# A change to a kernel

A Trainium2 kernel in raw Bass. Each change is traced through the code before it is run; then its result is given, and at the end why.

## The inputs

From the reference program:

~~~python
kernel_name = 'mk_seq_preln_d1_jaxref_r8_be3f04'
_drawn_inputs = setup_inputs
def setup_inputs(seed: int=0):
    np.random.seed(seed)
    _w = jnp.asarray
    def _L0_attn_setup():
        import jax, jax.numpy as jnp
        import numpy as np
        D_INNER, DT_RANK, D_STATE = (256, 64, 16)
        B_SZ, L = (2, 128)
        key = jax.random.key(seed)
        ks = jax.random.split(key, 4)
        x = jax.random.normal(ks[0], (B_SZ, L, D_INNER), dtype=jnp.float32)
        W_xproj = jax.random.normal(ks[1], (DT_RANK + 2 * D_STATE, D_INNER), dtype=jnp.float32) * (1.0 / np.sqrt(D_INNER))
        W_dt = jax.random.normal(ks[2], (D_INNER, DT_RANK), dtype=jnp.float32) * (1.0 / np.sqrt(DT_RANK))
        b_dt = jax.random.normal(ks[3], (D_INNER,), dtype=jnp.float32) * 0.01
        A_log = jnp.log(jnp.broadcast_to(jnp.arange(1, D_STATE + 1, dtype=jnp.float32), (D_INNER, D_STATE)))
        D = jnp.ones((D_INNER,), dtype=jnp.float32)
        return {'x': x, 'W_xproj': W_xproj, 'W_dt': W_dt, 'b_dt': b_dt, 'A_log': A_log, 'D': D}
    _L0_attn_in = _L0_attn_setup()
    def _L0_ffn_setup():
        import jax, jax.numpy as jnp
        import numpy as np
        B, S, D_IN, D_OUT, E = (4, 128, 256, 256, 32)
        MASK_DENSITY = 0.3
        THRESH = 0.5
        key = jax.random.key(seed)
        k_x, k_w, k_m, k_r = jax.random.split(key, 4)
        x = jax.random.normal(k_x, (B, S, D_IN), dtype=jnp.float32)
        bound = np.sqrt(1.0 / D_IN) * np.sqrt(3.0)
        weight = jax.random.uniform(k_w, (D_OUT, D_IN), minval=-bound, maxval=bound, dtype=jnp.float32)
        scale = jnp.ones((D_OUT,), dtype=jnp.float32)
        expert_masks = (jax.random.uniform(k_m, (E, D_OUT, D_IN)) < MASK_DENSITY).astype(jnp.float32)
        router_w = 0.01 * jax.random.normal(k_r, (E, D_IN), dtype=jnp.float32)
        return {'x': x, 'weight': weight, 'scale': scale, 'expert_masks': expert_masks, 'router_w': router_w}
    _L0_ffn_in = _L0_ffn_setup()
    _d = {'L0_attn_x': _L0_attn_in['x'], 'L0_attn_W_xproj': _L0_attn_in['W_xproj'], 'L0_attn_W_dt': _L0_attn_in['W_dt'], 'L0_attn_b_dt': _L0_attn_in['b_dt'], 'L0_attn_A_log': _L0_attn_in['A_log'], 'L0_attn_D': _L0_attn_in['D'], 'L0_ffn_weight': _L0_ffn_in['weight'], 'L0_ffn_scale': _L0_ffn_in['scale'], 'L0_ffn_expert_masks': _L0_ffn_in['expert_masks'], 'L0_ffn_router_w': _L0_ffn_in['router_w']}
    _x0 = _d['L0_attn_x']
    _d['L0_attn_x'] = jax.random.normal(jax.random.fold_in(jax.random.key(seed), 1), (2, 1024, 256), dtype=_x0.dtype)
    del _x0
    return _d
def setup_inputs(seed=0):
    import zlib
    import numpy as np
    out = dict(_drawn_inputs(seed))
    spreads = {'L0_attn_D': (1.0, 0.2), 'L0_ffn_scale': (1.0, 0.2)}
    factors = {'L0_attn_b_dt': 8.0}
    for name, (base, spread) in spreads.items():
        noise = np.random.default_rng([zlib.crc32(name.encode()), seed]).standard_normal(out[name].shape)
        drawn = base * np.exp(spread * noise) if base else spread * noise
        out[name] = jnp.asarray(drawn.astype(out[name].dtype))
    for name, factor in factors.items():
        out[name] = (out[name] * factor).astype(out[name].dtype)
    return out
~~~

## The kernel

This version passes the check below. Parts that the changes do not touch are left out, as marked.

~~~python
import concourse.bass as bass
from concourse import mybir
from contextlib import ExitStack
P = 128
B, L, D = 2, 1024, 256
R, N = 64, 16
E = 32
T = B * L
TB = T // P
LB = L // P
DH = D // P
HC = 512
LH = L // HC
M = 64
TILES = 64
# ... lines 16 to 21 left out
HELD = 6
POOL_STATES = (2, 5, 8, 11, 14)
GROUPS = B * DH
TURNS = GROUPS * N
MASK_FROM = N + 4
SPAN = 2 * D + 2 - D
SKIP = 2 * T
EPS = 1e-5
C_ID, C_TRI, C_ONE, C_RE, C_TILE, C_GO, C_TOK, C_END = 0, 128, 256, 384, 416, 480, 992, 1008
def selective_scan_then_routed_ternary_ffn(nc, x, w_xproj, w_dt, b_dt, a_log, d_skip,
                                           weight, scale, masks, router_w, consts, out):
    fp32, fp16, bf16 = mybir.dt.float32, mybir.dt.float16, mybir.dt.bfloat16
    i32 = mybir.dt.int32
    ALU, ACT, AX = mybir.AluOpType, mybir.ActivationFunctionType, mybir.AxisListType
# ... lines 36 to 38 left out
    with ctx:
        def sb(name, shape, dt=fp32):
            return ctx.enter_context(nc.sbuf_tensor(name, shape, dt))
        def sem(name):
            return ctx.enter_context(nc.semaphore(name))
        cst = sb("cst", [P, C_END])
# ... lines 45 to 47 left out
        tri_bf = sb("tri_bf", [P, P], bf16)
        ones_bf = sb("ones_bf", [P, P], bf16)
        pick = sb("pick", [96, E], bf16)
        x_sb = sb("x_sb", [P, TB, D])
        xn = sb("xn", [P, TB, D])
# ... lines 53 to 71 left out
        wqT = sb("wqT", [P, DH, D], fp16)
# ... lines 73 to 77 left out
        ve = sb("ve", [P, TB])
        lnv = sb("lnv", [P, TB])
        r0 = sb("r0", [P, TB])
        rr = sb("rr", [P, TB])
        rt = sb("rt", [P, TB])
        rstd = sb("rstd", [P, TB])
        shift = sb("shift", [P, TB])
# ... lines 85 to 87 left out
        h = h_and_prod[:, 0:HELD * L].rearrange("p (a l) -> p a l", a=HELD)
        b_apart = h_and_prod[:, HELD * L:(HELD + 2) * L].rearrange("p (a l) -> p a l", a=2)
# ... lines 90 to 93 left out
        wT = sb("wT", [P, E, DH, D], fp16)
        flat = "p a l -> p (a l)"
        before = h_and_prod[:, 4 * L:8 * L]
        wx_nat = before[0:96, 1024:1024 + D]
        wd_nat = before[:, 1536:1536 + DH * R].rearrange("p (h r) -> p h r", h=DH)
        early = wT[:, :, :, :].rearrange("p e h o -> p (e h o)").bitcast(fp32)
        zb = early[:, 0:4 * HC].rearrange("p (q c) -> p q c", q=4)
        soft = early[:, 4 * HC:8 * HC].rearrange("p (q c) -> p q c", q=4)
        bc_rest = early[:, 8 * HC:10 * HC].rearrange("p (c n) -> p c n", c=LH)
        bc_mid = early[:, 10 * HC:11 * HC].bitcast(bf16).rearrange("p (c n) -> p c n", c=LH)
        bc_low = early[:, 11 * HC:12 * HC].bitcast(bf16).rearrange("p (c n) -> p c n", c=LH)
# ... lines 105 to 111 stand in the diff
        xsT_tiles = xsT.rearrange("p j b q (s t) -> p j (b q) s t", t=M)
        y_sb = cb[:, 0:2, :].rearrange("p j (q t d) -> p (j q) t d", t=2, d=D)
        high_low = rows[:, :, 0:D].bitcast(fp16)
        x1 = rows[:, :, SPAN:SPAN + D]
        top_w, token = rows[:, :, SPAN - 2], rows[:, :, SPAN - 1]
        mx = sb("mx", [P, TB])
        se = sb("se", [P, TB])
        spare = route[:, 1, L // 2:L]
        first = sb("first", [P, TB])
        oh = spare[:, 0:TB * E // 2].bitcast(bf16).rearrange("p (t e) -> p t e", t=TB)
        incl, base = (spare[:, TB * E // 2 + n * E:TB * E // 2 + (n + 1) * E] for n in range(2))
        pos = sb("pos", [P, TB], i32)
        te_f = route[0:TILES, 0, L // 2:L // 2 + 1]
        te = sb("te", [1, TILES], i32)
        no_token = sb("no_token", [P, 8])
        to_token = sb("to_token", [P, 8], i32)
        zero = wT[:, E - 4:E, :, :].rearrange("p e h o -> p (e h o)").bitcast(fp32)[:, 0:ROW]
        bank = ctx.enter_context(nc.psum_tensor("bank", [P, 8, HC], fp32))
# ... lines 130 to 135 left out
        mask_ps = w_ps[:, 0:DH * D // 2].bitcast(bf16)
# ... lines 137 to 144 left out
        s_cast = sem("constants_cast")
        s_wq = sem("ternary_ready")
        s_wps = sem("weights_transposed")
        s_wsb = sem("weights_evacuated")
        s_w2 = sem("second_layer_weights_evacuated")
# ... lines 150 to 176 left out
        s_sign = sem("weight_signs_ready")
# ... lines 178 to 184 left out
        s_da = sem("decay_ready")
        s_bx = sem("bx_ready")
# ... lines 187 to 192 left out
        s_wt = sem("mask_evacuated")
        s_wm = sem("expert_weights_ready")
        s_wmp = sem("expert_weights_ready_from_gpsimd")
# ... lines 196 to 198 left out
        s_shift = sem("shift_ready")
        s_xn2 = sem("xn2_ready")
        s_xn2v = sem("xn2_ready_from_vector")
        s_hi = sem("high_parts_ready")
        s_lo = sem("low_parts_ready")
# ... lines 204 to 210 stand in the diff
        s_oh = sem("onehot_ready")
        s_inblk = sem("ranks_in_expert_ready")
        s_rank = sem("ranks_ready")
        s_pos = sem("positions_ready")
# ... lines 215 to 234 left out
        s_topw = sem("softmax_weights_ready")
# ... lines 236 to 238 left out
        lanes = slice(R, 96)
        PROMPT = 2
        LAG = 3
        POOLED = TB - 2
# ... lines 243 to 252 stand in the diff
        where = bank[:, rank_bank, :].rearrange("p (t e) -> p t e", e=E)
        cnt, ntile = (bank[:, logit_bank[1], LB * E + n * E:LB * E + (n + 1) * E].bitcast(i32) for n in range(2))
        pos_f = bank[:, logit_bank[1], LB * E + 2 * E:LB * E + 2 * E + TB]
        pool_turns = [k for k in range(TURNS) if k % N in POOL_STATES]
        of_pool = [sum(1 for p in pool_turns if p < k) for k in range(TURNS + 1)]
        of_dve = [k - of_pool[k] for k in range(TURNS + 1)]
# ... lines 259 to 263 left out
        LOGITS_AT = {2 * N + 8 + t: t for t in range(LB)}
        HALF_LOGITS_AT = {3 * N + 8 + t: t for t in range(LB)}
# ... lines 266 to 274 left out
        def _(sp):
# ... lines 276 to 281 left out
            sp.dma_start(scale_bc[:, :], scale.partition_broadcast(P)).then_inc(s_late, 16)
# ... lines 283 to 285 left out
            def load_c(k):
# ... lines 287 to 291 left out
                sp.dma_start(cb[:, k % RING, :], bc_rows[b, N + n, :].partition_broadcast(P)).then_inc(s_c[k % RING], 16)
# ... lines 293 to 344 left out
        def _(pool):
            pool.memset(zero, 0.0).then_inc(s_zero, 1)
            pool.wait_ge(s_cst, 16)
            pool.tensor_tensor(pick[:, :], ident[0:96, 0:32], ident[0:96, 32:64], ALU.add).then_inc(s_pick, 1)
            pool.wait_ge(s_pick, 1)
            pool.tensor_tensor(pick[:, :], pick[:, :], ident[0:96, 64:96], ALU.add).then_inc(s_pick, 1)
            pool.tensor_copy(ident_bf[:, :], ident).then_inc(s_idbf, 1)
            pool.wait_ge(s_late, 16 * LATE)
            pool.tensor_scalar(w_neg[:, :, :], w_nat[:, :, :], -0.25, None, ALU.is_lt).then_inc(s_sign, 1)
            pool.tensor_scalar(w_pos[:, :, :], w_nat[:, :, :], 0.25, None, ALU.is_gt).then_inc(s_sign, 1)
            pool.wait_ge(s_sign, 2)
            pool.tensor_tensor(w_nat[:, :, :], w_pos[:, :, :], w_neg[:, :, :], ALU.subtract).then_inc(s_wq, 1)
            for dh in range(DH):
                pool.tensor_scalar(diag_d[:, dh, :], ident, dsk[:, dh:dh + 1], None, ALU.mult).then_inc(s_diag, 1)
            pool.wait_ge(s_rstd, 2)
            for t in range(POOLED, TB):
                pool.tensor_scalar(xn[:, t, :], x_sb[:, t, :], mv[:, t, 0:1], rstd[:, t:t + 1],
                                   ALU.subtract, ALU.mult).then_inc(s_xnpool, 1)
            def bx(k):
                i, b, dh = of_pool[k], k // (DH * N), k // N % DH
                pool.wait_ge(s_bload[i % 2], 16 * (i // 2 + 1))
                pool.wait_ge(s_u, 2 if k < N else 4 if k < 2 * N else 8)
                pool.tensor_tensor(b_buffer(k), b_buffer(k), u[:, dh, b * L:(b + 1) * L], ALU.mult).then_inc(s_gbx, 1)
            def product(k):
# ... lines 369 to 372 left out
                pool.tensor_tensor(here, here, cb[:, j, :], ALU.mult).then_inc(s_prod, 1)
            def bc_subtract_high(b, c):
                cols = slice(b * L + c * HC, b * L + (c + 1) * HC)
                pool.wait_ge(s_bchi, LH * b + c + 1)
                pool.tensor_tensor(bc_rest[lanes, c, :], xd[lanes, c * HC:(c + 1) * HC], bc3[lanes, cols],
                                   ALU.subtract).then_inc(s_rest, 1)
                pool.wait_ge(s_rest, LH * b + c + 1)
            def bc_subtract_middle(b, c):
                pool.wait_ge(s_bcmid, LH * b + c + 1)
                pool.tensor_tensor(bc_low[lanes, c, :], bc_rest[lanes, c, :], bc_mid[lanes, c, :], ALU.subtract).then_inc(s_bclow, 1)
                pool.wait_ge(s_bclow, LH * b + c + 1)
            pool.wait_ge(s_xnpool, TB - POOLED)
            for c in range(LH):
                bc_subtract_high(0, c)
            pool.wait_ge(s_bx, 1)
            for c in range(LH):
                bc_subtract_middle(0, c)
            for k in range(TURNS):
                if k + 2 in pool_turns:
                    bx(k + 2)
                if k < TURNS - 1:
                    product(k)
                if k in HIGH_AT or k in MIDDLE_AT:
                    pool.wait_ge(s_prod, k + 1)
                if k in HIGH_AT:
                    bc_subtract_high(1, HIGH_AT[k])
                if k in MIDDLE_AT:
# ... lines 400 to 421 stand in the diff
            for q in range(QUADS):
                f = q % 4
                for blk in range(2):
                    pool.wait_ge(s_fin, q * 2 + (blk + 1))
# ... lines 426 to 430 left out
        def _(act):
            act.dma_start(cst[:, :], consts).then_inc(s_cst, 16)
# ... lines 433 to 438 left out
            def rstd_guess(n, blocks):
                act.wait_ge(s_ve, n)
                act.activation(lnv[:, blocks], ve[:, blocks], ACT.Ln).then_inc(s_lnv, 1)
                act.wait_ge(s_lnv, n)
                act.activation(r0[:, blocks], lnv[:, blocks], ACT.Exp, scale=-0.5).then_inc(s_r0, 1)
            def xnT_out(b, q, src):
                act.wait_ge(s_xnps, DH * LH * b + q + 1)
                dh, c = q % DH, q // DH
                act.activation(xnT[:, dh, b * L + c * HC:b * L + (c + 1) * HC], src, ACT.Copy).then_inc(s_xnsb, 1)
            def low_out(b, c, src):
# ... lines 449 to 453 left out
                act.activation(xd[:, c * HC:(c + 1) * HC], src[0:96, :], ACT.Copy).then_inc(s_low, 1)
            def soft_part(m, src):
# ... lines 456 to 465 left out
                act.activation(soft[:, m % 4, :], soft[:, m % 4, :], ACT.Exp, scale=-1.0).then_inc(s_exp, 1)
                act.wait_ge(s_exp, m + 1)
                act.activation(delta_ps[m], soft[:, m % 4, :], ACT.Ln, bias=1.0).then_inc(s_soft, 1)
            def delta_out(m):
# ... lines 470 to 472 left out
                act.activation(delta[:, dh, cols], delta_ps[m], ACT.Copy).then_inc(s_dsb, 1)
            def bc_high(b, c):
                act.wait_ge(s_low, LH * b + c + 1)
                act.activation(bc3[lanes, b * L + c * HC:b * L + (c + 1) * HC], xd[lanes, c * HC:(c + 1) * HC],
                               ACT.Copy).then_inc(s_bchi, 1)
            def bc_middle(b, c):
                act.wait_ge(s_rest, LH * b + c + 1)
                act.activation(bc_mid[lanes, c, :], bc_rest[lanes, c, :], ACT.Copy).then_inc(s_bcmid, 1)
            def bc_move(b, c, part):
                src = (bc_mid, bc_low)[part]
                act.wait_ge((s_bcmid, s_bclow)[part], LH * b + c + 1)
                act.activation(bc3[32 * part:32 * part + 32, b * L + c * HC:b * L + (c + 1) * HC], src[lanes, c, :],
                               ACT.Copy).then_inc(s_bc3, 1)
            rstd_guess(1, slice(0, LB))
            wd_ps, wx_ps = bank[0:R, 6, 0:D], bank[:, 6, D:D + DH * 96]
            act.wait_ge(s_wps, 1)
            act.activation(wxT[:, :, :], wx_ps.rearrange("p (h k) -> p h k", h=DH), ACT.Copy).then_inc(s_wsb, 1)
            act.activation(wdT[:, :], wd_ps, ACT.Copy).then_inc(s_wsb, 1)
# ... lines 491 to 493 left out
            act.activation(a_exp[:, :, :], alog[:, :, :], ACT.Exp).then_inc(s_amul, 1)
            act.wait_ge(s_amul, 1)
            act.activation(a_neg[:, :, :], a_exp[:, :, :], ACT.Copy, scale=-1.0).then_inc(s_a, 1)
            low_out(0, 0, bank[:, 4, :])
            rstd_guess(2, slice(LB, TB))
# ... lines 499 to 504 left out
                              ).then_inc(s_mask[e % 4], 16)
            def mask_out(e):
                act.wait_ge(s_mps, e + 1)
                if e + 4 < E:
# ... lines 509 to 515 stand in the diff
                    to = b_ps[k % 2]
                    if k >= 2:
                        act.wait_ge(s_scan, k - 1)
                else:
                    to = dA[:, k % RING, :]
                    if k >= RING:
                        act.wait_ge(s_scan, k - 3)
                act.activation(to, delta[:, dh, b * L:(b + 1) * L], ACT.Exp, scale=a_neg[:, dh, n:n + 1]).then_inc(s_da, 1)
            def y_out(g, c=None):
                act.wait_ge(s_sum, N * (g + 1) if c is None else TURNS + c)
                cols = slice(0, L) if c is None else slice(c * HC, (c + 1) * HC)
                act.activation(yT[:, g // DH, g % DH, cols], yacc[:, cols], ACT.Copy).then_inc(s_yT, 1)
            act.wait_ge(s_a, 1)
            for c in range(LH):
                act.wait_ge(s_u, c + 1)
                ins = act.activation(dA[:, 0, c * HC:(c + 1) * HC], delta_ps[c], ACT.Exp, scale=a_neg[:, 0, 0:1])
                if c == 0:
                    xnT_out(1, 1, bank[:, xn_bank[1], :])
            ins.then_inc(s_da, 1)
# ... lines 535 to 546 left out
            for k in range(TURNS):
# ... lines 548 to 570 left out
                if k in (N + 2, N + 3):
                    for part in range(2):
                        bc_move(1, k - N - 2, part)
                if k == ROUTER_AT + 1:
                    act.wait_ge(s_wps, 2)
                    act.activation(rwT[:, :, :], rw_ps.rearrange("p (h e) -> p h e", h=DH), ACT.Copy).then_inc(s_w2, 1)
                    act.activation(rw_part[:, :, :], rw_ps.rearrange("p (h e) -> p h e", h=DH), ACT.Copy,
                                   scale=-1.0 / D).then_inc(s_w2, 1)
                if k == CENTRE_AT + 1:
                    act.wait_ge(s_wps, 3)
                    act.activation(rw_mid[:, :, :], rw_mid_ps.rearrange("p (h e) -> p h e", h=DH), ACT.Copy).then_inc(s_w2, 1)
                if k == SIGNS_AT + 1:
                    act.wait_ge(s_wps, 4)
                    act.activation(wqT[:, :, :], r_ps.rearrange("p (h o) -> p h o", h=DH), ACT.Copy).then_inc(s_w2, 1)
            act.activation(ident16[:, :], ident, ACT.Copy).then_inc(s_cast, 1)
            act.activation(tri_bf[:, :], cst[:, C_TRI:C_TRI + P], ACT.Copy).then_inc(s_cast, 1)
            act.activation(ones_bf[:, :], cst[:, C_ONE:C_ONE + P], ACT.Copy).then_inc(s_cast, 1)
            def x1_out(r):
                act.wait_ge(s_yps, r + 1)
                act.activation(x1[:, 2 * r:2 * r + 2, :], bank[:, x1_bank[r], :].rearrange("p (t d) -> p t d", d=D),
                               ACT.Copy).then_inc(s_x1, 1)
            def apply(t):
                act.activation(xn[:, t, :], x1[:, t, :], ACT.Identity, scale=rstd[:, t:t + 1],
                               bias=shift[:, t:t + 1]).then_inc(s_xn2, 1)
# ... lines 595 to 603 stand in the diff
            for r in range(4):
                x1_out(r)
# ... lines 606 to 618 stand in the diff
            high_part(1)
            for r in range(4, 8):
                x1_out(r)
            rstd_guess(4, slice(LB, TB))
            act.wait_ge(s_shift, 2)
            act.wait_ge(s_logit, 2)
            for t in (8, 9):
                apply(t)
# ... lines 627 to 632 stand in the diff
            act.wait_ge(s_xn2, 12)
            act.wait_ge(s_xn2v, 4)
            high_part(3)
            def quad_out(q, j, head=False):
# ... lines 637 to 639 left out
                act.activation(xsT_tiles[:, j, :, 0::2, :], bank[:, j, :].bitcast(fp16).rearrange("p (a s t) -> p a s t", s=2, t=M),
                               ACT.Copy).then_inc(s_tsb, 1)
            act.wait_ge(s_pad, 1)
            for blk in range(2):
                if blk == 0:
                    act.wait_ge(s_tps0, 1)
                    src, done = first_tps, s_tsb0
                else:
                    act.wait_ge(s_tps, 1)
                    src, done = bank[:, 0, :].bitcast(fp16)[:, 4 * P:8 * P], s_tsb
                act.activation(xsT_tiles[:, 0, 4 * blk:4 * blk + 4, 0::2, :], src.rearrange("p (a s t) -> p a s t", s=2, t=M),
                               ACT.Copy).then_inc(done, 1)
# ... lines 652 to 656 left out
        def _(dve):
            step = [0]
            def then_next(ins):
                step[0] += 1
                ins.then_inc(s_dve, 1)
                dve.wait_ge(s_dve, step[0])
            def norm_stats(blocks, src=x_sb, between=None):
                for t in range(blocks.start, blocks.stop):
                    if x_wait and t % 4 == 0:
                        dve.wait_ge(s_x[t // 4], 16)
                    last = dve.bn_stats(st[:, t, :], src[:, t, :])
# ... lines 668 to 670 left out
                for t in range(blocks.start, blocks.stop):
                    last = dve.bn_aggr(mv[:, t, :], st[:, t, :])
                then_next(last)
                dve.tensor_scalar(ve[:, blocks], mv[:, blocks, 1], EPS, None, ALU.add).then_inc(s_ve, 1)
                if between is not None:
                    between(1)
            def norm_apply(n, blocks, done, src=x_sb, apply=None):
# ... lines 678 to 681 left out
                dve.tensor_tensor(rstd[:, blocks], rr[:, blocks], r0[:, blocks], ALU.mult).then_inc(s_rstd, 1)
                dve.wait_ge(s_rstd, n)
                for t in range(blocks.start, blocks.stop if apply is None else apply):
                    dve.tensor_scalar(xn[:, t, :], src[:, t, :], mv[:, t, 0:1], rstd[:, t:t + 1],
                                      ALU.subtract, ALU.mult).then_inc(done, 1)
# ... lines 687 to 706 left out
            def scan(k):
# ... lines 708 to 711 left out
                else:
# ... lines 713 to 718 left out
                    else:
                        dve.wait_ge(s_bready, of_dve[k] - FED + 1)
                    dve.tensor_tensor(bx, rows_of_b, u[:, dh, b * L:(b + 1) * L], ALU.mult).then_inc(s_bx, 1)
                    dve.wait_ge(s_bx, of_dve[k] + 1)
                dve.wait_ge(s_da, k + 1)
                if k >= HELD:
                    dve.wait_ge(s_sum, k - HELD + 1)
                dve.tensor_tensor_scan(h[:, k % HELD, :], decays, bx, 0.0, ALU.mult, ALU.add).then_inc(s_scan, 1)
            dve.wait_ge(s_u, 2)
            for k in range(TURNS):
                if k % N == 0 and k:
                    dve.wait_ge(s_u, 4 if k == N else 8)
# ... lines 731 to 734 left out
            last = TURNS - 1
            dve.wait_ge(s_crow, 1)
            dve.wait_ge(s_scan, TURNS)
            for c in range(LH):
                cols = slice(c * HC, (c + 1) * HC)
                dve.tensor_tensor(h[:, last % HELD, cols], h[:, last % HELD, cols], b_ps[(last + 1) % 2][:, cols],
                                  ALU.mult).then_inc(s_last, 1)
            def stats(half, first):
                for t in range(half * LB + first * 4, half * LB + first * 4 + 4):
                    if t % 2 == 0:
                        dve.wait_ge(s_x1, t // 2 + 1)
                    last = dve.bn_stats(st[:, t, :], x1[:, t, :])
                if first == 0:
                    return
                then_next(last)
                for t in range(half * LB, half * LB + LB):
                    last = dve.bn_aggr(mv[:, t, :], st[:, t, :])
                then_next(last)
                blocks = slice(half * LB, half * LB + LB)
                dve.tensor_scalar(ve[:, blocks], mv[:, blocks, 1], EPS, None, ALU.add).then_inc(s_ve, 1)
            def rstd_and_shift(half):
                blocks = slice(half * LB, half * LB + LB)
                dve.wait_ge(s_r0, half + 3)
                then_next(dve.tensor_tensor(rr[:, blocks], r0[:, blocks], r0[:, blocks], ALU.mult))
                then_next(dve.tensor_tensor(rt[:, blocks], rr[:, blocks], ve[:, blocks], ALU.mult))
                then_next(dve.tensor_scalar(rr[:, blocks], rt[:, blocks], -0.5, 1.5, ALU.mult, ALU.add))
                dve.tensor_tensor(rstd[:, blocks], rr[:, blocks], r0[:, blocks], ALU.mult).then_inc(s_rstd, 1)
                dve.wait_ge(s_rstd, half + 3)
                dve.scalar_tensor_tensor(shift[:, blocks], mv[:, blocks, 0], -1.0, rstd[:, blocks],
                                         ALU.mult, ALU.mult).then_inc(s_shift, 1)
            from_end = cst[:, C_RE:C_RE + E].unsqueeze(1).to_broadcast([P, LB, E])
            def largest(half):
                t = slice(half * LB, (half + 1) * LB)
                dve.wait_ge(s_logit, half + 1)
                then_next(dve.tensor_reduce(mx[:, t], diff[half], AX.X, ALU.max))
                dve.tensor_tensor(diff[half], diff[half], mx[:, t].unsqueeze(2).to_broadcast([P, LB, E]), ALU.subtract).then_inc(s_diff, 1)
            def one_hot(half):
                t = slice(half * LB, (half + 1) * LB)
                dve.wait_ge(s_diff, half + 1)
# ... lines 774 to 822 stand in the diff
            dve.tensor_reduce(te_f, past, AX.X, ALU.add).then_inc(s_tcol, 1)
            dve.wait_ge(s_trow, 1)
# ... lines 825 to 834 stand in the diff
                dve.wait_ge(s_xs2 if s == 2 and sent is None else s_xs[s // 2], times)
                if sent is not None:
                    dve.wait_ge(s_out[f], sent)
                dve.tensor_scalar(no_token[:, here], rows_of[:, :, SPAN - 1], 0.0, float(SKIP), ALU.is_equal, ALU.mult).then_inc(s_none, 1)
                dve.wait_ge(s_mm, q + 1)
                dve.tensor_tensor(y_sb[:, f, :, :], bank[:, 2 + f, :].rearrange("p (t d) -> p t d", t=2),
                                  scale_bc[:, :].unsqueeze(1).to_broadcast([P, 2, D]), ALU.mult).then_inc(s_ysb, 1)
                dve.wait_ge(s_none, q + 1)
                dve.scalar_tensor_tensor(to_token[:, here], no_token[:, here], -1.0, rows_of[:, :, SPAN - 1],
                                         ALU.add, ALU.add).then_inc(s_to, 1)
                dve.wait_ge(s_ysb, q + 1)
                dve.wait_ge(s_to, q + 1)
                for blk in range(2):
                    dve.scalar_tensor_tensor(y_sb[:, f, blk, :], y_sb[:, f, blk, :], rows_of[:, blk, SPAN - 2:SPAN - 1],
                                             rows_of[:, blk, SPAN:SPAN + D], ALU.mult, ALU.add).then_inc(s_fin, 1)
            def finish_first():
                dve.wait_ge(s_rest0, 16)
                for blk in range(2):
                    one, here = xs_sb[:, 0, blk, :], slice(blk, blk + 1)
                    no = dve.tensor_scalar(no_token[:, here], one[:, SPAN - 1:SPAN], 0.0, float(SKIP), ALU.is_equal, ALU.mult)
                    if blk == 0:
                        then_next(no)
# ... lines 857 to 870 left out
                    dve.scalar_tensor_tensor(y_sb[:, 0, blk, :], y_sb[:, 0, blk, :], one[:, SPAN - 2:SPAN - 1],
                                             one[:, SPAN:SPAN + D], ALU.mult, ALU.add).then_inc(s_fin, 1)
# ... lines 873 to 879 left out
        def _(pe):
# ... lines 881 to 885 left out
            for dh in range(DH):
                mm = pe.transpose(wd_ps[:, dh * P:(dh + 1) * P], wd_nat[:, dh, :], ident)
            mm.then_inc(s_wps, 1)
            def turn_xn(b, q, dst):
                dh, c = q % DH, q // DH
                for t in range(4):
# ... lines 892 to 896 left out
                    mm = pe.transpose(dst[:, t * P:(t + 1) * P], xn[:, blk, dh * P:(dh + 1) * P], ident)
                mm.then_inc(s_xnps, 1)
            def project(b, c, dst):
                cols = slice(b * L + c * HC, b * L + (c + 1) * HC)
                pe.wait_ge(s_xnsb, DH * LH * b + DH * (c + 1))
                for dh in range(DH):
                    mm = pe.matmul(dst[0:96, :], wxT[:, dh, :], xnT[:, dh, cols], start=(dh == 0), stop=(dh == DH - 1))
# ... lines 904 to 930 left out
            def b_rows(k):
# ... lines 932 to 934 left out
                for c in range(LH):
                    cols = slice(b * L + c * HC, b * L + (c + 1) * HC)
                    mm = pe.matmul(b_ps[k % 2][:, c * HC:(c + 1) * HC], pick[:, n:n + 1].to_broadcast([96, P]),
                                   bc3[:, cols], start=True, stop=True)
                mm.then_inc(s_bready, 1)
            def turn_signs(dst):
                for ic in range(DH):
                    for oc in range(DH):
                        mm = pe.transpose(dst[:, ic * D + oc * P:ic * D + (oc + 1) * P],
                                          w_nat[:, oc, ic * P:(ic + 1) * P], ident)
                mm.then_inc(s_wps, 1)
            def turn_mask(e, j, times):
                pe.wait_ge(s_mask[j], times)
                pe.wait_ge(s_wt, e)
                for ic in range(DH):
                    for oc in range(DH):
                        mm = pe.transpose(mask_ps[:, ic * D + oc * P:ic * D + (oc + 1) * P],
                                          mask_upper[:, j, oc, ic * P:(ic + 1) * P], ident_bf[:, :])
                mm.then_inc(s_mps, 1)
            def skip_and_residual(g, t):
# ... lines 955 to 958 left out
                pe.matmul(cols, x_sb[:, b * LB + t, dh * P:(dh + 1) * P], ident,
                          start=False, stop=False, skip_group_check=True)
            def sums(k, j, first=False, last=False, apart=False):
                if k < TURNS - 1:
                    pe.wait_ge(s_prod, k + 1)
                for c in range(LH):
                    if k == TURNS - 1:
                        pe.wait_ge(s_last, c + 1)
                    mm = pe.matmul(yacc[:, c * HC:(c + 1) * HC], ident, h[:, j, c * HC:(c + 1) * HC],
                                   start=first, stop=last, skip_group_check=True)
                    if apart and c == 0:
                        mm.then_inc(s_sum, 1)
                mm.then_inc(s_sum, 1)
# ... lines 972 to 976 left out
            def logits(half, t, dh, first):
                return pe.matmul(bank[:, logit_bank[half], t * E:(t + 1) * E], yT[:, half, dh, t * P:(t + 1) * P],
                                 rw_mid[:, dh, :], start=first, stop=(dh == DH - 1), skip_group_check=True)
            def last_c_row():
                k = TURNS - 1
                pe.wait_ge(s_scan, k)
                for c in range(LH):
                    cols = slice(L + c * HC, L + (c + 1) * HC)
# ... lines 985 to 990 stand in the diff
                    last_c_row()
                if k + 1 == 2 * N:
                    pe.wait_ge(s_bc3, 4 * LH)
                if k + 1 == FED + 1:
                    pe.wait_ge(s_bc3, 2 * LH)
                if FED <= k + 1 < TURNS and k + 1 not in pool_turns:
                    b_rows(k + 1)
                if k >= N and n == LAG:
# ... lines 999 to 1006 stand in the diff
                    pe.wait_ge(s_xnsb, 2 * DH * LH)
                prepare(k)
                if k == ROUTER_AT:
                    pe.wait_ge(s_dsb, B * DH * LH)
                    pe.wait_ge(s_u, B * DH * LH)
                    for dh in range(DH):
                        mm = pe.transpose(rw_ps[:, E * dh:E * dh + E], rw_nat[:, dh * P:(dh + 1) * P], ident[0:E, 0:E])
                    mm.then_inc(s_wps, 1)
                if k == CENTRE_AT:
                    pe.wait_ge(s_w2, 2)
                    for dh in range(DH):
                        here = rw_mid_ps[:, E * dh:E * dh + E]
                        pe.matmul(here, ident, rwT[:, dh, :], start=True, stop=False)
                        pe.matmul(here, cst[:, C_ONE:C_ONE + P], rw_part[:, 0, :], start=False, stop=False)
                        mm = pe.matmul(here, cst[:, C_ONE:C_ONE + P], rw_part[:, 1, :], start=False, stop=True)
                    mm.then_inc(s_wps, 1)
                if k == SIGNS_AT:
                    pe.wait_ge(s_w2, 3)
                    pe.wait_ge(s_wq, 1)
                    turn_signs(r_ps)
                if k in LOGITS_AT:
                    pe.wait_ge(s_w2, 4)
                    for dh in range(DH):
                        mm = logits(0, LOGITS_AT[k], dh, first=(dh == 0))
                    if LOGITS_AT[k] == LB - 1:
                        mm.then_inc(s_logit, 1)
                if k in HALF_LOGITS_AT:
                    pe.wait_ge(s_wt, E)
                    pe.wait_ge(s_yT, GROUPS - 1)
                    logits(1, HALF_LOGITS_AT[k], 0, first=(HALF_LOGITS_AT[k] == 0))
                if 0 <= k - MASK_FROM < E:
                    turn_mask(k - MASK_FROM, k % 4, 16 * ((k - MASK_FROM) // 4 + 1))
            def turn_x1(r):
                for t in range(2):
                    for dh in range(DH):
                        blk = 2 * r + t
# ... lines 1043 to 1075 stand in the diff
            pe.wait_ge(s_te, 1)
            pe.wait_ge(s_scat0, 16 * NEARLY)
            keep_clock(16, bank[:, 5, :])
            def loaded(s, head):
                return (s_xs1 if s == 1 else s_xs2 if s == 2 else s_xs[s // 2]) if head else s_xs[s // 2]
            def turn(q, s, times, head=False, early=False):
# ... lines 1082 to 1087 left out
                for blk in range(2):
                    for part in range(4):
                        at = (4 * blk + part) * P
                        mm = pe.transpose(tps[:, at:at + P], parts[:, blk, part * P:(part + 1) * P], ident16[:, :])
                mm.then_inc(s_tps, 1)
# ... lines 1093 to 1097 left out
            def multiply(q, f, experts, head=False):
# ... lines 1099 to 1101 left out
                for tile in range(4):
                    blk, odd = tile // 2, tile % 2
                    for part in range(4):
                        mm = pe.matmul(bank[:, 2 + f, blk * D:(blk + 1) * D],
                                       xsT[:, f % 2, blk, part, odd * M:odd * M + P],
                                       wT[:, bass.ds(experts[tile], 1), part % 2, :].rearrange("p e o -> p (e o)"),
                                       start=(odd == 0 and part == 0), stop=(odd == 1 and part == 3))
                mm.then_inc(s_mm, 1)
            experts = [experts_of(q) for q in range(2)]
            def turn_first(blk):
# ... lines 1112 to 1114 left out
                for part in range(4):
                    mm = pe.transpose(dst[:, part * P:(part + 1) * P], parts[:, part * P:(part + 1) * P], ident16[:, :])
                mm.then_inc(s_tps0 if blk == 0 else s_tps, 1)
            def multiply_first(blk):
                pe.wait_ge(s_tsb0 if blk == 0 else s_tsb, 1)
                dst = first_y if blk == 0 else bank[:, 2, D:2 * D]
                for odd in range(2):
                    for part in range(4):
                        mm = pe.matmul(dst, xsT[:, 0, blk, part, odd * M:odd * M + P],
# ... lines 1124 to 1133 stand in the diff
            experts[0] = experts_of(2)
            multiply(1, 1, experts[1], head=True)
            experts[1] = experts_of(3)
            turn(2, 2, 16, head=True)
            for s in range(3, 8):
# ... lines 1139 to 1148 left out
def _constants():
# ... lines 1150 to 1155 left out
    c[:, C_TILE:C_TILE + TILES] = np.arange(TILES)
    c[:, C_GO:C_GO + E * TB] = np.arange(E * TB) % TB > 0
    c[:, C_TOK:C_TOK + TB] = 1 + np.arange(P)[:, None] + P * np.arange(TB)
# ... lines 1159 to 1174 left out
~~~

## The check

Each version is built for the chip and then run in the instruction-level simulator with its race detector on. The run must end, and the outputs must be finite and agree with the reference within bounds. A version can fail by a data race, a semaphore race, a deadlock, NaN or inf, wrong values, a read of memory that it has not written, or a refusal by the build. The simulator fills memory that was never written with NaN and refuses most reads of bytes that still belong to an earlier tile. The race detector takes semaphore waits and drains, with what follows from them, as order. Queue order serves between TensorE's matmuls and transposes, except in the row-tile case below; on another engine it does not order a compute instruction's write after an earlier compute instruction's read, whatever the distance. It also counts as data races, when nothing orders them, two engines on one PSUM bank and 32-partition quadrant, reads included; two matmuls from different row tiles of one tiling mode into one bank and quadrant; and two Pool instructions in which different Q7 cores both read or both write the same 16 partitions, the cores being counted from each operand's start partition. A wait on an engine's compute instruction covers its earlier compute instructions. Most reads of SBUF or PSUM bytes last written under another tensor's name are refused, padding included.

## Change 1, to the kernel above

~~~diff
--- before.py
+++ after.py
@@ -105,7 +105,6 @@
         w_neg, w_pos = (early[:, n * HC:(n + 1) * HC].rearrange("p (h i) -> p h i", h=DH) for n in range(12, 14))
         after = dA[:, :, :].rearrange(flat)
         ex = after[:, 0:TB * E].rearrange("p (t e) -> p t e", t=TB)
-        upto = after[:, 2 * TB * E:3 * TB * E]
         past = after[0:TILES, TB * E:TB * E + E]
         xsT = xn[:, :, :].rearrange("p t d -> p (t d)")[:, 0:2 * 2 * 4 * 3 * M // 2].bitcast(fp16).rearrange(
             "p (j b q t) -> p j b q t", j=2, b=2, q=4)
@@ -204,7 +203,9 @@
         s_lov = sem("low_parts_ready_from_vector")
         s_logit = sem("logits_ready")
         s_diff = sem("diff_ready")
-        s_diffs = sem("scaled_diff_ready")
+        s_count = sem("counts_ready")
+        s_words = sem("signs_in_psum")
+        s_tok = sem("token_numbers_ready")
         s_tcol = sem("tile_experts_in_a_column")
         s_trow = sem("tile_experts_in_a_row")
         s_ex = sem("exp_ready")
@@ -243,10 +244,15 @@
         FED, AHEAD = 2, 3
         Q4 = TB // 4
         NEARLY = TB - 2
-        x1_bank = (2, 3, 4, 5, 5, 2, 3, 0)
+        x1_bank = (2, 3, 4, 5, 2, 3, 0, 1)
         logit_bank = (6, 7)
-        upto_bank, rank_bank, te_bank = 6, 4, 5
-        sign_ps = bank[:, 1, :]
+        rank_bank, te_bank = 4, 5
+        count_ps = bank[:, te_bank, TILES:TILES + E]
+        POOL_EXPERTS = 8
+        def as_words(halves):
+            return halves.bitcast(i32)
+        signs = wqT[:, :, :].rearrange("p h o -> p (h o)")
+        sign_ps = bank[:, 6, 0:DH * D // 2]
         first_tps, first_y = bank[:, 6, 0:D].bitcast(fp16), bank[:, 7, 0:D]
         diff, cand = ([bank[:, logit_bank[half], n * LB * E:(n + 1) * LB * E].rearrange("p (t e) -> p t e", e=E)
                        for half in range(B)] for n in range(2))
@@ -400,22 +406,23 @@
                     bc_subtract_middle(1, MIDDLE_AT[k])
             pool.wait_ge(s_wt, E)
             pool.wait_ge(s_w2, 4)
-            mine = wT[:, E - 8:E, :, :].rearrange("p e h o -> p e (h o)")
-            pool.tensor_tensor(mine, mine, wqT[:, :, :].rearrange("p h o -> p (h o)").unsqueeze(1).to_broadcast([P, 8, DH * D]),
-                               ALU.mult).then_inc(s_wmp, 1)
-            for q in range(Q4 // 2):
-                pool.wait_ge(s_hi, q + 1)
-                pool.tensor_tensor(high_low[:, 4 * q:4 * q + 4, D:2 * D], xn[:, 4 * q:4 * q + 4, :],
-                                   high_low[:, 4 * q:4 * q + 4, 0:D], ALU.subtract).then_inc(s_lo, 1)
-            pool.wait_ge(s_lo, Q4 // 2)
+            mine = wT[:, E - POOL_EXPERTS:E, :, :].rearrange("p e h o -> p e (h o)")
+            pool.tensor_tensor(mine, mine, signs.unsqueeze(1).to_broadcast([P, POOL_EXPERTS, DH * D]), ALU.mult).then_inc(s_wmp, 1)
+            pool.wait_ge(s_bx, of_dve[TURNS])
+            pool.wait_ge(s_da, TURNS)
+            pool.tensor_copy(token, cst[:, C_TOK:C_TOK + TB]).then_inc(s_tok, 1)
+            pool.wait_ge(s_hi, 1)
+            pool.tensor_tensor(high_low[:, 0:4, D:2 * D], xn[:, 0:4, :], high_low[:, 0:4, 0:D], ALU.subtract).then_inc(s_lo, 1)
+            pool.wait_ge(s_tok, 1)
+            pool.wait_ge(s_lo, 1)
             pool.wait_ge(s_zeroed, 16 * BLOCKS)
             for t in range(TB):
                 if t == 0 or t == PROMPT:
                     pool.wait_ge(s_pos, 1 if t == 0 else 2)
                 if t % LB == 0:
                     pool.wait_ge(s_topw, t // LB + 1)
-                if t >= LB and t % 4 == 0:
-                    pool.wait_ge(s_lov, t // 4 - Q4 // 2 + 1)
+                if t and t % 4 == 0:
+                    pool.wait_ge(s_lov, t // 4)
                 pool.indirect_dma_start(xs, bass.IndirectOffsetOnAxis(ap=pos[:, t:t + 1], axis=0),
                                         rows[:, t, :], None).then_inc(s_scat0 if t < NEARLY else s_scat, 16)
             pool.memset(xsT_tiles[:, :, :, 1, :].rearrange("p j a t -> p (j a) t"), 0.0).then_inc(s_pad, 1)
@@ -509,7 +516,8 @@
                     load_mask(e + 4)
                 if e == E - 4:
                     act.wait_ge(s_zeroed, 16 * BLOCKS)
-                act.activation(wT[:, e, :, :].rearrange("p h o -> p (h o)"), mask_ps, ACT.Copy).then_inc(s_wt, 1)
+                act.activation(wT[:, e, :, :].rearrange("p h o -> p (h o)"), mask_ps, ACT.Copy,
+                               scale=-1.0 if e < E - POOL_EXPERTS else 1.0).then_inc(s_wt, 1)
             def decay(k):
                 b, dh, n = k // (DH * N), k // N % DH, k % N
                 if k in pool_turns:
@@ -595,9 +603,13 @@
             def high_part(q):
                 act.activation(high_low[:, 4 * q:4 * q + 4, 0:D], xn[:, 4 * q:4 * q + 4, :], ACT.Copy).then_inc(s_hi, 1)
             def exp_of(half):
-                t = slice(half * LB, (half + 1) * LB)
-                act.wait_ge(s_diffs, half + 1)
-                act.activation(ex[:, t, :], ex[:, t, :], ACT.Exp).then_inc(s_ex, 1)
+                act.wait_ge(s_oh, half + 1)
+                act.wait_ge(s_shift, half + 1)
+                for t in range(LB):
+                    at = half * LB + t
+                    ins = act.activation(ex[:, at, :], diff[half][:, t, :], ACT.Exp, scale=rstd[:, at:at + 1],
+                                         accum_out=se[:, at:at + 1])
+                ins.then_inc(s_ex, 1)
             act.wait_ge(s_bx, of_dve[TURNS])
             if pool_turns:
                 act.wait_ge(s_gbx, len(pool_turns))
@@ -606,13 +618,13 @@
             for c in range(LH):
                 y_out(GROUPS - 1, c)
             rstd_guess(3, slice(0, LB))
-            exp_of(0)
             act.wait_ge(s_shift, 1)
             act.wait_ge(s_logit, 1)
             for t in range(4):
                 apply(t)
             act.wait_ge(s_xn2, 4)
             high_part(0)
+            exp_of(0)
             for t in range(4, 8):
                 apply(t)
             act.wait_ge(s_xn2, 8)
@@ -627,6 +639,7 @@
             act.wait_ge(s_xn2, 10)
             act.wait_ge(s_xn2v, 2)
             high_part(2)
+            act.wait_ge(s_pos, 2)
             exp_of(1)
             for t in (14, 15):
                 apply(t)
@@ -774,49 +787,44 @@
                 then_next(dve.scalar_tensor_tensor(cand[half], diff[half], 0.0, from_end, ALU.is_equal, ALU.mult))
                 then_next(dve.tensor_reduce(first[:, t], cand[half], AX.X, ALU.max))
                 dve.tensor_tensor(oh[:, t, :], cand[half], first[:, t].unsqueeze(2).to_broadcast([P, LB, E]), ALU.is_equal).then_inc(s_oh, 1)
-            def scaled(half):
-                t = slice(half * LB, (half + 1) * LB)
-                dve.tensor_tensor(ex[:, t, :], diff[half], rstd[:, t].unsqueeze(2).to_broadcast([P, LB, E]),
-                                  ALU.mult).then_inc(s_diffs, 1)
             def weights(half):
                 t = slice(half * LB, (half + 1) * LB)
                 dve.wait_ge(s_ex, half + 1)
-                then_next(dve.tensor_reduce(se[:, t], ex[:, t, :], AX.X, ALU.add))
-                dve.reciprocal(top_w[:, t], se[:, t])
-                dve.tensor_copy(token[:, t], cst[:, C_TOK + half * LB:C_TOK + (half + 1) * LB]).then_inc(s_topw, 1)
+                dve.reciprocal(top_w[:, t], se[:, t]).then_inc(s_topw, 1)
             largest(0)
             one_hot(0)
             stats(0, 0)
             stats(0, 1)
             rstd_and_shift(0)
-            scaled(0)
             largest(1)
             one_hot(1)
-            weights(0)
-            dve.wait_ge(s_rank, 1)
-            then_next(dve.tensor_tensor_scan(upto, cst[:, C_GO:C_GO + E * TB], bank[:, upto_bank, :], 0.0, ALU.mult, ALU.add))
-            then_next(dve.tensor_scalar(cnt, upto[:, TB - 1::TB], float(M - 1), None, ALU.add))
+            dve.wait_ge(s_count, 1)
+            then_next(dve.tensor_scalar(cnt, count_ps, float(M - 1), None, ALU.add))
             then_next(dve.tensor_scalar(ntile, cnt, M.bit_length() - 1, None, ALU.arith_shift_right))
             then_next(dve.tensor_tensor_scan(incl, cst[:, C_ONE:C_ONE + E], ntile, 0.0, ALU.mult, ALU.add))
             then_next(dve.tensor_tensor(base, incl, ntile, ALU.subtract))
+            def low_part(q):
+                dve.wait_ge(s_hi, q + 1)
+                dve.tensor_tensor(high_low[:, 4 * q:4 * q + 4, D:2 * D], xn[:, 4 * q:4 * q + 4, :],
+                                  high_low[:, 4 * q:4 * q + 4, 0:D], ALU.subtract).then_inc(s_lov, 1)
+            dve.wait_ge(s_rank, 1)
             for t in (slice(0, PROMPT), slice(PROMPT, TB)):
-                then_next(dve.tensor_tensor(where[:, t, :], where[:, t, :], upto.rearrange("p (e t) -> p t e", e=E)[:, t, :], ALU.add))
                 then_next(dve.scalar_tensor_tensor(where[:, t, :], base.unsqueeze(1).to_broadcast([P, t.stop - t.start, E]),
                                                    float(M), where[:, t, :], ALU.mult, ALU.add))
                 then_next(dve.tensor_tensor(where[:, t, :], where[:, t, :], oh[:, t, :], ALU.mult))
                 then_next(dve.tensor_reduce(pos_f[:, t], where[:, t, :], AX.X, ALU.add))
                 dve.tensor_copy(pos[:, t], pos_f[:, t]).then_inc(s_pos, 1)
+                if t.start == 0:
+                    weights(0)
+            low_part(1)
             stats(1, 0)
             stats(1, 1)
             rstd_and_shift(1)
             for t in range(LB + 2, LB + 6):
                 dve.tensor_scalar(xn[:, t, :], x1[:, t, :], mv[:, t, 0:1], rstd[:, t:t + 1],
                                   ALU.subtract, ALU.mult).then_inc(s_xn2v, 1)
-            scaled(1)
             for q in range(Q4 // 2, Q4):
-                dve.wait_ge(s_hi, q + 1)
-                dve.tensor_tensor(high_low[:, 4 * q:4 * q + 4, D:2 * D], xn[:, 4 * q:4 * q + 4, :],
-                                  high_low[:, 4 * q:4 * q + 4, 0:D], ALU.subtract).then_inc(s_lov, 1)
+                low_part(q)
                 if q == Q4 // 2:
                     weights(1)
             then_next(dve.tensor_scalar(past, incl[0:TILES, :], cst[0:TILES, C_TOK:C_TOK + 1], None, ALU.is_lt))
@@ -825,10 +833,12 @@
             dve.tensor_scalar(te[:, :], bank[0:1, te_bank, 0:TILES], float(E - 1), None, ALU.min).then_inc(s_te, 1)
             dve.wait_ge(s_wt, E)
             dve.wait_ge(s_w2, 4)
-            dve.wait_ge(s_wps, 5)
-            for e in range(0, E - 8, 8):
-                eight = wT[:, e:e + 8, :, :].rearrange("p e h o -> p e (h o)")
-                dve.tensor_tensor(eight, eight, sign_ps.unsqueeze(1).to_broadcast([P, 8, DH * D]), ALU.mult).then_inc(s_wm, 1)
+            dve.tensor_tensor(as_words(sign_ps), as_words(signs), as_words(signs), ALU.bitwise_and).then_inc(s_words, 1)
+            dve.wait_ge(s_words, 1)
+            for e in range(0, E - POOL_EXPERTS, 8):
+                eight = as_words(wT[:, e:e + 8, :, :].rearrange("p e h o -> p e (h o)"))
+                dve.tensor_tensor(eight, eight, as_words(sign_ps).unsqueeze(1).to_broadcast([P, 8, DH * D // 2]),
+                                  ALU.bitwise_and).then_inc(s_wm, 1)
             def finish(q, s, times, sent=None):
                 f, rows_of = s % 4, xs_sb[:, s // 2, 2 * (s % 2):2 * (s % 2) + 2, :]
                 here = slice(2 * f, 2 * f + 2)
@@ -985,6 +995,9 @@
                     mm = pe.matmul(b_ps[(k + 1) % 2][:, c * HC:(c + 1) * HC], pick[:, N + k % N:N + k % N + 1].to_broadcast([96, P]),
                                    bc3[:, cols], start=True, stop=True)
                 mm.then_inc(s_crow, 1)
+            def SUMS_AT(k):
+                done = max(0, k - LAG if k <= TURNS - 3 else k - LAG + 1)
+                return range(done, max(0, k + 1 - LAG if k < TURNS - 3 else k + 2 - LAG))
             for k in range(TURNS):
                 g, n = k // N, k % N
                 if k == TURNS - 1:
@@ -999,8 +1012,8 @@
                     pe.wait_ge(s_yT, g)
                 if k == LAG:
                     pe.wait_ge(s_dsb, 2)
-                if k >= LAG:
-                    sums(k - LAG, (k - LAG) % HELD, first=(n == LAG), last=(n == LAG - 1))
+                for j in SUMS_AT(k):
+                    sums(j, j % HELD, first=(j % N == 0), last=(j % N == N - 1))
                 if RING <= n < RING + LB:
                     skip_and_residual(g, n - RING)
                 if k == 1:
@@ -1043,33 +1056,44 @@
                         mm = pe.transpose(bank[:, x1_bank[r], t * D + dh * P:t * D + (dh + 1) * P],
                                           yT[:, blk // LB, dh, (blk % LB) * P:(blk % LB + 1) * P], ident)
                 mm.then_inc(s_yps, 1)
-            sums(TURNS - 3, (TURNS - 3) % HELD)
             pe.wait_ge(s_scan, TURNS)
             turn_x1(0)
             turn_x1(1)
+            sums(TURNS - 2, (TURNS - 2) % HELD)
             pe.wait_ge(s_last, LH)
             turn_x1(2)
             turn_x1(3)
-            sums(TURNS - 2, (TURNS - 2) % HELD)
             sums(TURNS - 1, (TURNS - 1) % HELD, last=True, apart=True)
             for c in range(LH):
                 pe.wait_ge(s_yT, GROUPS + c)
                 for t in range(4 * c, 4 * c + 4):
                     mm = logits(1, t, 1, first=False)
             mm.then_inc(s_logit, 1)
+            def ranks(half):
+                blocks = range(half * LB, (half + 1) * LB)
+                pe.wait_ge(s_oh, half + 1)
+                for t in blocks:
+                    mm = pe.matmul(count_ps, ones_bf[:, :], oh[:, t, :], start=(t == 0), stop=(t == TB - 1),
+                                   skip_group_check=True)
+                if half:
+                    mm.then_inc(s_count, 1)
+                pe.matmul(bank[:, rank_bank, half * LB * E:(half + 1) * LB * E], tri_bf[:, :],
+                          oh[:, blocks.start:blocks.stop, :].rearrange("p t e -> p (t e)"), start=(half == 0), stop=False,
+                          skip_group_check=True)
+                for t in blocks:
+                    mm = pe.matmul(bank[:, rank_bank, t * E:TB * E], ones_bf[:, :], oh[:, t:t + 1, :].to_broadcast([P, TB - t, E]),
+                                   start=False, stop=(t == TB - 1), skip_group_check=True)
+                if half:
+                    mm.then_inc(s_rank, 1)
             pe.wait_ge(s_x1, 4)
+            pe.wait_ge(s_cast, 3)
+            ranks(0)
             for r in range(4, 8):
                 turn_x1(r)
+            ranks(1)
             def keep_clock(n, dst):
                 for _ in range(n):
                     pe.matmul(dst, ident16[:, :], wqT[:, :, :].rearrange("p h o -> p (h o)"), start=True, stop=True)
-            pe.wait_ge(s_oh, 2)
-            pe.wait_ge(s_cast, 3)
-            oh_f = oh[:, :, :].rearrange("p t e -> p (t e)")
-            pe.matmul(bank[:, upto_bank, :].rearrange("p (e t) -> p e t", e=E), ones_bf[:, :], oh[:, :, :].rearrange("p t e -> p e t"),
-                      start=True, stop=True)
-            pe.matmul(bank[:, rank_bank, :], tri_bf[:, :], oh_f, start=True, stop=True).then_inc(s_rank, 1)
-            turn_signs(sign_ps)
             pe.wait_ge(s_x1, 8)
             pe.wait_ge(s_tcol, 1)
             pe.matmul(bank[0:1, te_bank, 0:TILES], te_f, ident[0:TILES, 0:TILES], start=True, stop=True).then_inc(s_trow, 1)
@@ -1124,10 +1148,10 @@
                                        wT[:, bass.ds(experts[0][2 * blk + odd], 1), part % 2, :].rearrange("p e o -> p (e o)"),
                                        start=(odd == 0 and part == 0), stop=(odd == 1 and part == 3))
                 mm.then_inc(s_mm0 if blk == 0 else s_mm, 1)
+            pe.wait_ge(s_wm, (E - POOL_EXPERTS) // 8)
+            pe.wait_ge(s_wmp, 1)
             for blk in range(2):
                 turn_first(blk)
-            pe.wait_ge(s_wm, E // 8 - 1)
-            pe.wait_ge(s_wmp, 1)
             multiply_first(0)
             turn(1, 1, 16, head=True, early=True)
             multiply_first(1)
~~~

### Trace

1. The hunks, in order.
 - `upto` view of `dA` is dropped.
 - Semaphores: `s_diffs` goes; `s_count`, `s_words`, `s_tok` come.
 - `x1_bank` becomes (2,3,4,5,2,3,0,1). `count_ps` is bank 5 columns 64:96. `sign_ps` moves from bank 1 to bank 6 columns 0:256. `signs`, `as_words` and `POOL_EXPERTS` are new.
 - Pool: writes `token`, keeps only low part 0, and the scatter waits on `s_lov` change.
 - `mask_out`: scale -1.0 for experts 0..23.
 - `exp_of`: reads `diff` in PSUM, with `accum_out` into `se`; its place in ACT's order moves, and `s_pos` 2 is waited for before half 1.
 - DVE: `scaled` goes, `weights` shrinks, counts replace the scan, `low_part` comes, expert weights use AND.
 - PE: `SUMS_AT`, the tail of sums, `ranks`, and the `s_wm`/`s_wmp` waits before `turn_first`.

2. Does AND give mask times sign? Signs are +1, -1, 0 in fp16: 0x3C00, 0xBC00, 0x0000. A mask of 1 scaled by -1 is 0xBC00. AND gives 0x3C00, 0xBC00, 0. A mask of 0 becomes 0x0000 or 0x8000; AND gives ±0. All are right, and packing two halves per i32 word keeps them apart. The Trainium skill's raw-bit mode says AND is exact on the 32-bit lane. Experts 24..31 keep scale 1.0 and Pool's multiply.
 Legality: the PSUM write is 4-byte, and the loop's instruction has one PSUM input, `sign_ps`. Shapes are [P,256] for `sign_ps` and [P,8,256] for the rest. `dve.wait_ge(s_words, 1)` orders the read after the write.

3. Is bank 6 free for `sign_ps`? It held `diff[0]` and `cand[0]`. ACT's `exp_of(0)` is the last reader, and DVE passes `dve.wait_ge(s_ex, half + 1)` in both `weights` calls before the write. The old `upto` matmul into bank 6 is gone. PE's next use is `first_tps`, now behind `pe.wait_ge(s_wm, (E - POOL_EXPERTS) // 8)`, which is 3; the loop over e = 0, 8, 16 makes 3. The removed wait for `s_wps` 5 goes with the removed `turn_signs(sign_ps)`. This closes.

4. `SUMS_AT` with LAG 3, TURNS 64. k=2: range(0,0). k=3: range(0,1). k=40: range(37,38). k=60: range(57,58). k=61: done 58, end 60, so 58 and 59. k=62: 60. k=63: 61. After the loop come 62 and 63. Each occurs once; `first` holds at j = 0, 16, 32, 48, and `last` at 15, 31, 47, with 63 passed explicitly.
 Can an earlier sum hang? At k=61, sum 59 needs `s_prod` 60, so scan 59, whose B row was issued by k=58; it needs `s_sum` 54, long supplied. At k=62, `b_rows(63)` is issued before sum 60. Scan 63 needs `s_sum` 58, supplied at k=61. Sum 62, now before the `s_last` wait, needs product 62, which needs nothing from later PE work in the printed lines. `s_sum` reaches 63, then 64 and 65 from the apart sum, which is what `y_out` waits for.

5. Banks of `turn_x1`. r = 0, 1 go after `s_scan` TURNS; r = 2, 3 after `s_last`. r = 4, 5 reuse banks 2 and 3 after `pe.wait_ge(s_x1, 4)`. r = 6, 7 take banks 0 and 1, where `yacc` presumably lies; its exact declaration is left out. PE has waited `s_yT` GROUPS+1 = 5, which is three whole groups plus two halves, so `yacc` is evacuated. `x1_out` uses the same tuple. Later PE work waits `s_x1` 8.

6. Ranks. Banks 4 and 5 were evacuated by `s_x1` 4. `count_ps` starts only at t=0 and accumulates 16 blocks; nothing else enters bank 5 in between. In bank 4 the half-0 triangle starts over columns 0:256 and clears the whole bank's bits, as the Trainium skill states on PSUM zero regions. Ones times block 0 covers 0:512: it adds on the first 256 and overwrites the rest. Block t then adds to columns from t·32 on, block 15 to 480:512. Each column block thus holds its triangle plus counts of blocks ≤ t, the same inclusive total as the old scan. The half-1 triangle adds, since its bits are set.
 The moving operand is [P,16-t,32] against a flat output; element counts agree, 512 at most. How the builder compares those ranks is not printed. `oh` half 1 is written apart from half 0 and awaited by `s_oh` 2.

7. Readers of the counts. DVE reads bank 5 after `s_count`, while PE proceeds in bank 4; PE's te matmul into bank 5 waits `s_tcol`, later on DVE. `where` is read after `s_rank`, and the base is added in the same formula without `upto`. Does ACT meet DVE on bank 7? `cnt`, `ntile`, `pos_f` and `diff[1]` share it. `act.wait_ge(s_pos, 2)` stands before `exp_of(1)`, and DVE's last bank 7 access then is the copy that increments `s_pos`. PE's `first_y` comes after `s_wm`, so after `s_ex` 2. Closed.

8. `exp_of`: exp(diff·rstd) with the row sum in `se` equals the former reduce. `s_shift` covers `rstd`, and `s_oh` covers `diff` and DVE's old reads of `dA` under `ex`. The increment on the last of eight covers the others. `weights` takes the reciprocal after `s_ex`.

9. Cycle search. `weights(0)` sits between the two position passes; ACT reaches `exp_of(0)` after `s_shift` 1 and `s_logit` 1. `low_part(1)` needs `s_hi` 2, which comes before ACT's `s_ve` 4 wait. `exp_of(1)` needs `s_pos` 2: DVE gets there with `s_rank`, whose PE side needs `s_oh` 2 and has no wait in `turn_x1`. `low_part(2)` needs `s_hi` 3, issued before `exp_of(1)`; then `weights(1)` takes `s_ex` 2. No cycle.

10. Pool's `token` write is earlier than before. `rows` is declared in left-out lines; the printed `x1_out` guards (`s_bx`, `s_gbx`) point to it lying over `u`, and the new `s_da` wait to `delta`. DVE's reads of `u` end at `s_bx` 44; ACT's reads of `delta` end at `s_da` 64. Pool's own reads of `u` end with bx(62), which scan 62 consumes; DVE's multiply for k=63 follows that scan, so `s_bx` 44 carries it, though that scan's wait is left out. Token columns are apart from x1, high, low and top_w.

11. Scatter. t=0..3: `s_tok`, `s_lo` 1, `s_hi` 1, `s_topw` 1. t=4: `s_lov` 1, which is `low_part(1)` after `s_hi` 2. t=8: 2. t=12: 3. DVE increments in that order. x1 is covered through `s_topw`, after `stats`. The pad memset lies within the 1536 floats of `xsT`, `xn` blocks 0..5, whose readers are covered by `s_lo` and `s_lov`.

12. No fault stands. The riskiest new access is ACT's `diff[1]` read in bank 7 beside DVE's positions, closed by `act.wait_ge(s_pos, 2)`; next is Pool's early `token` write, closed by `s_bx` and `s_da` as far as printed. What remains open is the builder's view of the flat output with a 3-D moving operand, and the undeclared overlay. The forecast is a pass.

Verdict before the run: it passes the check (chance of passing: 79 in 100).

### Result

The version passed the check. It also gave the right result on a Trainium2 chip.

## Why change 1 passed

A near version failed with a data race:

~~~text
RaceCondition: Single-core race (core 0)
READ(bank) without proper synchronization with prior op WRITE(bank) which is DVE instruction #263, but this READ is only synchronized with DVE instructions through #261.
Prior Instruction I-1887 : DVE TensorTensor wait:S[second_layer_weights_evacuated]>=4 out=[dt.int32@bank_set+3072:[[4096, 128], [1, 256]]] in=[dt.int32@wqT_set:[[256, 128], [1, 256]], dt.int32@wqT_set:[[256, 128], [1, 256]]] op=AluOpType.bitwise_and  update:S[signs_in_psum]++1
[cut]
~~~

From that version to this one:

~~~diff
--- before.py
+++ after.py
@@ -205,5 +205,5 @@
         s_diff = sem("diff_ready")
         s_count = sem("counts_ready")
-        s_sign = sem("signs_in_psum")
+        s_words = sem("signs_in_psum")
         s_tok = sem("token_numbers_ready")
         s_tcol = sem("tile_experts_in_a_column")
@@ -834,6 +834,6 @@
             dve.wait_ge(s_wt, E)
             dve.wait_ge(s_w2, 4)
-            dve.tensor_tensor(as_words(sign_ps), as_words(signs), as_words(signs), ALU.bitwise_and).then_inc(s_sign, 1)
-            dve.wait_ge(s_sign, 1)
+            dve.tensor_tensor(as_words(sign_ps), as_words(signs), as_words(signs), ALU.bitwise_and).then_inc(s_words, 1)
+            dve.wait_ge(s_words, 1)
             for e in range(0, E - POOL_EXPERTS, 8):
                 eight = as_words(wT[:, e:e + 8, :, :].rearrange("p e h o -> p e (h o)"))
~~~

The sign write and its first reader are both on DVE, and the Trainium skill's VectorE page says a same-engine read after a write needs a semaphore. What keeps it right is that `dve.wait_ge(s_words, 1)` can be met by one increment only, that of the `bitwise_and` into `sign_ps`.

The near version named that semaphore `s_sign`. The kernel already has `s_sign = sem("weight_signs_ready")`, and the later `s_sign = sem("signs_in_psum")` rebinds the Python name before the engine code uses it. Pool's two increments, on `w_neg` and `w_pos`, then go to the new semaphore and bring it to 2 early. Pool's own `pool.wait_ge(s_sign, 2)` still works, but DVE's wait for 1 no longer proves that the AND finished.

The message fits. Its prior instruction I-1887 is the `bitwise_and` with `update:S[signs_in_psum]++1`, DVE #263, and the read is synchronized only through #261. The reader is cut off; it is likely the first expert AND, which reads `as_words(sign_ps)`. With the name `s_words`, the value 1 means the signs are in PSUM.

The trace in hindsight. Step 2 decided it, with "orders the read after the write". The conclusion is true, but the step did not test that `s_words` was distinct from the older `s_sign`, which is the risk the near run shows.

Step 4 is false in two clauses. The first is "scan 59, whose B row was issued by k=58". Since 59 % 16 = 11 is in `POOL_STATES`, PE issues no `b_rows(59)`; Pool's `bx(59)`, started at k=57, makes the product that the scan takes. The second is that `s_sum` 58 is "supplied at k=61": sum 57, at k=60, already brings `s_sum` to 58. The no-hang conclusion stands.

The pass settles the flat output with a 3-D moving operand in `ranks`, and the overlay of `token` in step 10. Steps 5 and 10 rested on left-out declarations; step 10 also on a left-out scan wait.

To carry over. When a change adds a semaphore to a long kernel, search for its Python name among the existing ones: a rebound name lets another engine's increments meet the new wait, and the VectorE write and read it guarded are then unordered.
